# A change to a kernel

A Trainium2 kernel in Tile for eight cores. Each change is traced through the code before it is run; then its result is given, and at the end why.

## The inputs

From the reference program:

~~~python
kernel_name = 'mk_seq_preln_d1_jaxref_r8_926a77'
~~~

The reference program's inputs, by name, type and shape, before any split over the cores:

~~~text
L0_attn_hidden_states: bfloat16 [8, 512, 256]
L0_attn_wq: bfloat16 [256, 256]
L0_attn_wk: bfloat16 [256, 256]
L0_attn_wv: bfloat16 [256, 256]
L0_attn_wo: bfloat16 [256, 256]
L0_attn_rel_pos: bfloat16 [127, 8]
L0_ffn_w_gate_up: bfloat16 [2048, 256]
L0_ffn_w_proj: bfloat16 [256, 1024]
~~~

## The kernel

This version passes the check below.

~~~python
import math
import numpy as np
import ml_dtypes
import concourse.bass as bass
import concourse.tile as tile
from concourse import mybir
F32 = mybir.dt.float32
BF16 = mybir.dt.bfloat16
ALU = mybir.AluOpType
ACT = mybir.ActivationFunctionType
AX = mybir.AxisListType
S = 512
D = 256
NH = 32
HD = 8
NJ = 8
SQ8 = math.sqrt(8.0)
KAPPA = 2.4
BAND = 252
BLOCKS = [(0, 256), (256, 256)]
def input_shard_spec():
    ax = ("core_a", "core_b", "hbm")
    return {
        "L0_attn_hidden_states": (ax, None, None),
        "L0_ffn_w_gate_up": (ax, None),
        "L0_ffn_w_proj": (None, ax),
    }
def _constants():
    bf = np.zeros((128, 2176), np.float32)
    bf[:, 0:128] = np.eye(128)
    bf[:, 128:256] = np.eye(128)[::-1]
    selq = bf[:, 256:384]
    selk = bf[:, 384:512]
    for g in range(4):
        for i in range(8):
            selq[i, 32 * g + 24 + i] = 1.0
            selk[i, 32 * g + 24 + i] = 1.0
        selk[8, 32 * g + 8:32 * g + 16] = -2.0
        selk[8, 32 * g + 16:32 * g + 24] = 1.0
    q = np.arange(512)
    hi = bf[:, 512:1024]
    lo = bf[:, 1024:1536]
    kk = bf[:, 1536:2048]
    kk[8] = 1.0
    for r in range(2):
        for c in range(4):
            hi[4 * r + c] = q < c * 128 - 62
            lo[4 * r + c] = q > c * 128 + 189
            kk[4 * r + c] = (q // 128) == c
    f = np.zeros((128, 388), np.float32)
    j = np.arange(380)
    f[np.clip(252 - j, 0, 126), j] = 1.0
    f[0:4, 380] = 1.0
    f[4:8, 381] = 1.0
    f[:, 382] = np.where((np.arange(128) % 32) // 8 == 1, 0.0, -3e38)
    return bf.astype(ml_dtypes.bfloat16), f
def kernel(tc, ins, outs):
    nc = tc.nc
    x_in = ins["L0_attn_hidden_states"]
    wgu_in = ins["L0_ffn_w_gate_up"]
    wp_in = ins["L0_ffn_w_proj"]
    out = outs[0]
    cbf_np, cf_np = _constants()
    cbf_d = nc.inline_tensor(cbf_np, name="cbf")
    cf_d = nc.inline_tensor(cf_np, name="cf32")
    brow_d = nc.dram_tensor("brow_scratch", [1, 384], BF16)
    P = tc.sbuf_pool(name="persist", bufs=1)
    W = tc.sbuf_pool(name="work", bufs=2)
    EP = tc.sbuf_pool(name="epool", bufs=6)
    PS = tc.psum_pool(name="ps_s", bufs=2)
    PV = tc.psum_pool(name="ps_v", bufs=1)
    PM = tc.psum_pool(name="ps_m", bufs=3)
    with P as pp, W as wk, EP as ep, PS as ps, PV as pv, PM as pm:
        V, A, T, G = nc.vector, nc.scalar, nc.tensor, nc.gpsimd
        x = pp.tile([128, 4, D], BF16, name="x")
        nc.sync.dma_start(out=x[:], in_=x_in[:, :, :].rearrange("o (t p) d -> p (o t) d", p=128))
        cbf = pp.tile([128, 2176], BF16, name="cbf_sb")
        nc.scalar.dma_start(out=cbf[:], in_=cbf_d[:, :])
        wraw = {}
        for n, e in (("wq", nc.sync), ("wk", nc.scalar), ("wv", nc.sync), ("wo", nc.sync)):
            wraw[n] = pp.tile([128, 2, D], BF16, name="raw_" + n)
            e.dma_start(out=wraw[n][:], in_=ins["L0_attn_" + n][:, :].rearrange("(c p) d -> p c d", p=128))
        cf = pp.tile([128, 388], F32, name="cf_sb")
        nc.scalar.dma_start(out=cf[:], in_=cf_d[:, :])
        rp = pp.tile([127, HD], BF16, name="rp")
        nc.scalar.dma_start(out=rp[:], in_=ins["L0_attn_rel_pos"][:, :])
        rp9 = pp.tile([8, 2, HD], BF16, name="rp9")
        rpa = ins["L0_attn_rel_pos"][:, :]
        nc.sync.dma_start(out=rp9[:], in_=bass.AP(rpa.tensor, 0, [[0, 8], [126 * HD, 2], [1, HD]]))
        wg = pp.tile([128, 2, D], BF16, name="wg")
        nc.sync.dma_start(out=wg[:], in_=wgu_in[:, :].rearrange("(c p) d -> p c d", p=128))
        wpj = pp.tile([128, 2, 128], BF16, name="wpj")
        nc.sync.dma_start(out=wpj[:], in_=wp_in[:, :].rearrange("(c p) d -> p c d", p=128))
        ident = cbf[:, 0:128]
        selq = cbf[0:8, 256:384]
        selk = cbf[0:9, 384:512]
        mhi = cbf[0:8, 512:1024]
        mlo = cbf[0:8, 1024:1536]
        krow = cbf[0:9, 1536:2048]
        wqT = pp.tile([128, 2, NJ, 4, 32], BF16, name="wqT")
        wkT = pp.tile([128, 2, NJ, 4, 32], BF16, name="wkT")
        G.memset(wqT[:], 0.0)
        G.memset(wkT[:], 0.0)
        neghalf = pp.tile([128, 4], F32, name="neghalf")
        G.memset(neghalf[:], -0.5)
        vaug = pp.tile([128, 4, NH, 32], BF16, name="vaug")
        G.memset(vaug[:], 0.0)
        G.memset(vaug[:, :, :, 8:9], 1.0)
        ones = pp.tile([128, 1], BF16, name="ones")
        G.memset(ones[:], 1.0)
        def layernorm(src, n, dst, pre):
            st = wk.tile([128, n, 6], F32, name=pre + "st")
            mv = wk.tile([128, n, 2], F32, name=pre + "mv")
            ve = wk.tile([128, n], F32, name=pre + "ve")
            rs = wk.tile([128, n], F32, name=pre + "rs")
            for t in range(n):
                V.bn_stats(out=st[:, t, :], in_=src[:, t, :])
                V.bn_aggr(out=mv[:, t, :], in_=st[:, t, :])
            V.tensor_scalar(out=ve[:], in0=mv[:, :, 1], scalar1=1e-5, scalar2=None, op0=ALU.add)
            G.tensor_tensor(out=rs[:], in0=ve[:], in1=neghalf[:, 0:n], op=ALU.pow)
            for t in range(n):
                V.tensor_scalar(out=dst[:, t, :], in0=src[:, t, :], scalar1=mv[:, t, 0:1],
                                scalar2=rs[:, t:t + 1], op0=ALU.subtract, op1=ALU.mult)
        xn = pp.tile([128, 4, D], BF16, name="xn")
        layernorm(x, 4, xn, "a")
        def wtrans(n, dst):
            p = pm.tile([128, 2, D], BF16, name="m")
            for c in range(2):
                for o in range(2):
                    T.transpose(p[:, c, o * 128:(o + 1) * 128], wraw[n][:, o, c * 128:(c + 1) * 128], ident)
            V.tensor_copy(out=dst, in_=p[:])
        def wtrans_pad(n, dst, offs):
            p = pm.tile([128, 2, D], BF16, name="m")
            for c in range(2):
                for o in range(2):
                    T.transpose(p[:, c, o * 128:(o + 1) * 128], wraw[n][:, o, c * 128:(c + 1) * 128], ident)
            for c in range(2):
                for o in offs:
                    A.copy(out=dst[:, c, :, :, o:o + 8], in_=p[:, c, :].rearrange("p (j g d) -> p j g d", j=NJ, g=4))
        sqs = wk.tile([128, 2, D], F32, name="sqs")
        kn = pp.tile([128, 2], F32, name="kn")
        for c in range(2):
            A.activation(out=sqs[:, c, :], in_=wraw["wk"][:, c, :], func=ACT.Square, accum_out=kn[:, c:c + 1])
        half = pp.tile([128, 2], F32, name="half")
        G.memset(half[:], 0.5)
        G.tensor_tensor(out=kn[:], in0=kn[:], in1=half[:], op=ALU.pow)
        wraw["wqs"] = pp.tile([128, 2, D], BF16, name="raw_wqs")
        for c in range(2):
            V.tensor_scalar(out=wraw["wqs"][:, c, :], in0=wraw["wq"][:, c, :], scalar1=kn[:, c:c + 1], scalar2=KAPPA,
                            op0=ALU.mult, op1=ALU.mult)
        wtrans_pad("wq", wqT, (0,))
        wtrans_pad("wqs", wqT, (8, 16))
        wtrans_pad("wk", wkT, (0,))
        xnT = pp.tile([128, 2, S], BF16, name="xnT")
        xp = pm.tile([128, 2, S], BF16, name="m")
        for t in range(4):
            for c in range(2):
                T.transpose(xp[:, c, t * 128:(t + 1) * 128], xn[:, t, c * 128:(c + 1) * 128], ident)
        V.tensor_copy(out=xnT[:, 0, :], in_=xp[:, 0, :])
        A.copy(out=xnT[:, 1, :], in_=xp[:, 1, :])
        fr = pp.tile([8, 2], F32, name="fr")
        V.tensor_reduce(out=fr[:], in_=rp9[:], axis=AX.X, op=ALU.add)
        V.tensor_scalar(out=fr[:], in0=fr[:], scalar1=SQ8 / HD, scalar2=None, op0=ALU.mult)
        f0 = pp.tile([8, S], F32, name="f0")
        V.tensor_scalar(out=f0[:], in0=mlo, scalar1=fr[:, 0:1], scalar2=None, op0=ALU.mult)
        V.scalar_tensor_tensor(out=f0[:], in0=mhi, scalar=fr[:, 1:2], in1=f0[:], op0=ALU.mult, op1=ALU.add)
        fh = pp.tile([8, S], BF16, name="fh")
        V.tensor_copy(out=fh[:], in_=f0[:])
        fl = pp.tile([8, S], F32, name="fl")
        V.tensor_sub(out=fl[:], in0=f0[:], in1=fh[:])
        V.tensor_scalar(out=fl[:], in0=fl[:], scalar1=cf[0:8, 381:382], scalar2=None, op0=ALU.mult)
        qrow = pp.tile([8, S], BF16, name="qrow")
        V.scalar_tensor_tensor(out=qrow[:], in0=fh[:], scalar=cf[0:8, 380:381], in1=fl[:], op0=ALU.mult, op1=ALU.add)
        r = pp.tile([127, 1], F32, name="r")
        V.tensor_reduce(out=r[:], in_=rp[:], axis=AX.X, op=ALU.add)
        rrow = pm.tile([1, 380], F32, name="m")
        T.matmul(rrow[:], r[:], cf[0:127, 0:380], start=True, stop=True)
        erow = pp.tile([1, 384], BF16, name="erow")
        G.memset(erow[:], 0.0)
        A.activation(out=erow[:, 0:380], in_=rrow[:], func=ACT.Exp, scale=1.0 / HD)
        nc.sync.dma_start(out=brow_d[:, :], in_=erow[:])
        band = pp.tile([128, BAND], BF16, name="band")
        bandr = pp.tile([128, BAND], BF16, name="bandr")
        nc.sync.dma_start(out=bandr[:], in_=bass.AP(brow_d, 0, [[1, 128], [1, BAND]]))
        bandp = pm.tile([128, BAND], F32, name="m")
        T.matmul(bandp[:], cbf[:, 128:256], bandr[:], start=True, stop=True)
        V.tensor_copy(out=band[:], in_=bandp[:])
        qa, ka = [], []
        for j in range(NJ):
            for (lst, w, sel, row, nm) in ((ka, wkT, selk, krow, "ka"), (qa, wqT, selq, qrow[:], "qa")):
                t_ = pp.tile([128, S], BF16, name=f"{nm}{j}")
                p = pm.tile([128, S], F32, name="m")
                for c in range(2):
                    T.matmul(p[:], w[:, c, j, :, :].rearrange("p g d -> p (g d)"), xnT[:, c, :], start=(c == 0), stop=False)
                T.matmul(p[:], sel, row, start=False, stop=True)
                if nm == "qa":
                    V.tensor_scalar(out=t_[:], in0=p[:], scalar1=cf[:, 382:383], scalar2=None, op0=ALU.max)
                else:
                    V.tensor_copy(out=t_[:], in_=p[:])
                lst.append(t_)
            if j == 0:
                wvT = pp.tile([128, 2, D], BF16, name="wvT")
                wtrans("wv", wvT[:])
                for t in range(4):
                    p = pm.tile([128, D], F32, name="m")
                    for c in range(2):
                        T.matmul(p[:], xnT[:, c, t * 128:(t + 1) * 128], wvT[:, c, :], start=(c == 0), stop=(c == 1))
                    V.tensor_copy(out=vaug[:, t, :, 0:8], in_=p[:].rearrange("p (h d) -> p h d", d=8))
        woT = pp.tile([128, 2, D], BF16, name="woT")
        identf = pp.tile([128, 128], F32, name="identf")
        V.tensor_copy(out=identf[:], in_=ident)
        ctxn = pp.tile([128, 4, D], BF16, name="ctxn")
        h1 = pp.tile([128, 4, D], F32, name="h1")
        res = [pp.tile([128, q // 128, D], BF16, name=f"res{b}") for b, (_, q) in enumerate(BLOCKS)]
        wall = pp.tile([128, 8, 768], BF16, name="wall")
        def attention(q0, Q, j):
            ntt = Q // 128
            es = {}
            for gp in range(2):
                for cp in range(2):
                    sp = ps.tile([128, 2, 2, Q], F32, name="s")
                    for cc in range(2):
                        c = cp * 2 + cc
                        for gg in range(2):
                            g = gp * 2 + gg
                            T.matmul(sp[:, gg, cc, :], ka[j][32 * g:32 * g + 32, c * 128:(c + 1) * 128],
                                     qa[j][32 * g:32 * g + 32, q0:q0 + Q], start=True, stop=True,
                                     tile_position=(32 * g, 0))
                    e = ep.tile([128, 2, 2, Q], BF16, name="e")
                    A.activation(out=e[:], in_=sp[:], func=ACT.Exp, scale=1.0 / SQ8)
                    for cc in range(2):
                        c = cp * 2 + cc
                        lo, hi = max(q0, c * 128 - 62), min(q0 + Q, c * 128 + 190)
                        if lo < hi:
                            xo = lo - (c * 128 - 62)
                            V.tensor_tensor(out=e[:, :, cc, lo - q0:hi - q0], in0=e[:, :, cc, lo - q0:hi - q0],
                                            in1=band[:, None, xo:xo + hi - lo].broadcast_to([128, 2, hi - lo]), op=ALU.mult)
                    es[gp, cp] = e
            po = pv.tile([128, Q], F32, name="v")
            for c in range(4):
                for g in range(4):
                    h = 4 * j + g
                    T.matmul(po[32 * g:32 * g + 32, :], vaug[:, c, h, :], es[g // 2, c // 2][:, g % 2, c % 2, :],
                             start=(c == 0), stop=(c == 3), tile_position=(0, 32 * g))
            cu = wk.tile([128, Q], F32, name="cu")
            V.tensor_copy(out=cu[:], in_=po[:])
            pt = pm.tile([128, ntt, 4, 32], F32, name="m")
            for t in range(ntt):
                T.transpose(pt[:, t, :, :].rearrange("p g d -> p (g d)"), cu[:, t * 128:(t + 1) * 128], identf[:])
            rc = wk.tile([128, ntt, 4, 1], F32, name="rc")
            V.reciprocal(out=rc[:], in_=pt[:, :, :, 8:9])
            t0 = q0 // 128
            V.tensor_tensor(out=ctxn[:, t0:t0 + ntt, j * 32:(j + 1) * 32].rearrange("p t (g d) -> p t g d", g=4),
                            in0=pt[:, :, :, 0:8], in1=rc[:].broadcast_to([128, ntt, 4, 8]), op=ALU.mult)
        def quantize():
            pk = pp.tile([128, 768], BF16, name="pk")
            q_ = {}
            for nm, src, n in (("g", wg, 512), ("p", wpj, 256)):
                ng = n // 64
                w3 = src[:].rearrange("p c (g e) -> p (c g) e", e=64)
                sm = wk.tile([128, ng], F32, name="qsm")
                V.tensor_reduce(out=sm[:], in_=w3, axis=AX.X, op=ALU.add, apply_absolute_value=True)
                sc = wk.tile([128, ng], BF16, name="qsc")
                V.tensor_scalar(out=sc[:], in0=sm[:], scalar1=1.0 / 64, scalar2=None, op0=ALU.mult)
                V.tensor_scalar(out=sc[:], in0=sc[:], scalar1=1e-8, scalar2=None, op0=ALU.max)
                hp = wk.tile([128, ng], F32, name="qhp")
                V.tensor_scalar(out=hp[:], in0=sc[:], scalar1=0.5, scalar2=None, op0=ALU.mult)
                hn = wk.tile([128, ng], F32, name="qhn")
                V.tensor_scalar(out=hn[:], in0=sc[:], scalar1=-0.5, scalar2=None, op0=ALU.mult)
                ma = wk.tile([128, ng, 64], BF16, name="qma")
                mb = wk.tile([128, ng, 64], BF16, name="qmb")
                bc = lambda t: t[:].rearrange("p (g o) -> p g o", o=1).broadcast_to([128, ng, 64])
                V.tensor_tensor(out=ma[:], in0=w3, in1=bc(hp), op=ALU.is_gt)
                V.tensor_tensor(out=mb[:], in0=w3, in1=bc(hn), op=ALU.is_lt)
                G.tensor_tensor(out=ma[:], in0=ma[:], in1=mb[:], op=ALU.subtract)
                G.tensor_tensor(out=ma[:], in0=ma[:], in1=bc(sc), op=ALU.mult)
                G.tensor_tensor(out=mb[:], in0=ma[:], in1=w3, op=ALU.subtract)
                wq = wk.tile([128, ng, 64], BF16, name="qw" + nm)
                G.tensor_tensor(out=wq[:], in0=w3, in1=mb[:], op=ALU.add)
                q_[nm] = wq[:].rearrange("p g e -> p (g e)")
            p = pm.tile([128, 768], BF16, name="m")
            for c in range(2):
                for o in range(2):
                    T.transpose(p[:, c * 256 + o * 128:c * 256 + (o + 1) * 128],
                                q_["g"][:, o * 256 + c * 128:o * 256 + (c + 1) * 128], ident)
            for o in range(2):
                T.transpose(p[:, 512 + o * 128:512 + (o + 1) * 128], q_["p"][:, o * 128:(o + 1) * 128], ident)
            V.tensor_copy(out=pk[:], in_=p[:])
            with tc.collective(replica_groups=[list(range(8))], shared_outs=[wall[:]], sems=1) as cc:
                (recv,) = cc.sems
                inc = cc.remote_dma_broadcast_einops(wall[:], pk[:], remote_sem=recv, repeat="R p f -> S p R f")
                cc.wait_inc(recv, inc, acquire=[wall[:]])
        def post(b, q0, Q):
            ntt = Q // 128
            t0 = q0 // 128
            cT = wk.tile([128, 2, Q], BF16, name="cT")
            p = pm.tile([128, 2, Q], BF16, name="m")
            for t in range(ntt):
                for c in range(2):
                    T.transpose(p[:, c, t * 128:(t + 1) * 128], ctxn[:, t0 + t, c * 128:(c + 1) * 128], ident)
            V.tensor_copy(out=cT[:], in_=p[:])
            ao = pm.tile([128, ntt, D], F32, name="m")
            for t in range(ntt):
                for c in range(2):
                    T.matmul(ao[:, t, :], cT[:, c, t * 128:(t + 1) * 128], woT[:, c, :], start=(c == 0), stop=(c == 1))
            hh = h1[:, t0:t0 + ntt, :]
            V.tensor_tensor(out=hh, in0=ao[:], in1=x[:, t0:t0 + ntt, :], op=ALU.add)
            hn = wk.tile([128, ntt, D], BF16, name="hn")
            layernorm(hh, ntt, hn, "b")
            hnT = wk.tile([128, 2, Q], BF16, name="hnT")
            p = pm.tile([128, 2, Q], BF16, name="m")
            for t in range(ntt):
                for c in range(2):
                    T.transpose(p[:, c, t * 128:(t + 1) * 128], hn[:, t, c * 128:(c + 1) * 128], ident)
            V.tensor_copy(out=hnT[:], in_=p[:])
            hT = wk.tile([128, 8, Q], BF16, name="hT")
            hs = wk.tile([128, 8, Q], BF16, name="hs")
            for i in range(8):
                gu = pm.tile([128, 2, Q], F32, name="m")
                for u in range(2):
                    for c in range(2):
                        T.matmul(gu[:, u, :], wall[:, u * 4 + i // 2, c * 256 + (i % 2) * 128:c * 256 + (i % 2) * 128 + 128],
                                 hnT[:, c, :], start=(c == 0), stop=(c == 1))
                th = wk.tile([128, Q], F32, name="th")
                A.activation(out=th[:], in_=gu[:, 0, :], func=ACT.Tanh, scale=0.5)
                a = wk.tile([128, Q], F32, name="aa")
                V.scalar_tensor_tensor(out=a[:], in0=th[:], scalar=1.0, in1=gu[:, 0, :], op0=ALU.add, op1=ALU.mult)
                V.tensor_tensor(out=hT[:, i, :], in0=a[:], in1=gu[:, 1, :], op=ALU.mult)
                G.tensor_tensor(out=hs[:, i, :], in0=hT[:, i, :], in1=hT[:, i, :], op=ALU.mult)
            yp = pm.tile([128, ntt, D], F32, name="m")
            ss = pm.tile([128, ntt], F32, name="m")
            for t in range(ntt):
                for i in range(8):
                    T.matmul(yp[:, t, :], hT[:, i, t * 128:(t + 1) * 128], wall[:, i, 512:768], start=(i == 0), stop=(i == 7))
                for i in range(8):
                    T.matmul(ss[:, t:t + 1], hs[:, i, t * 128:(t + 1) * 128], ones[:], start=(i == 0), stop=(i == 7))
            ms = wk.tile([128, ntt], F32, name="ms")
            V.tensor_scalar(out=ms[:], in0=ss[:], scalar1=1.0 / 1024, scalar2=4 * 1.1920929e-07, op0=ALU.mult, op1=ALU.add)
            rs = wk.tile([128, ntt], F32, name="rs2")
            G.tensor_tensor(out=rs[:], in0=ms[:], in1=neghalf[:, 0:ntt], op=ALU.pow)
            for t in range(ntt):
                V.scalar_tensor_tensor(out=res[b][:, t, :], in0=yp[:, t, :], scalar=rs[:, t:t + 1], in1=hh[:, t, :],
                                       op0=ALU.mult, op1=ALU.add)
            ga = pp.tile([128, 8, ntt * D], BF16, name=f"ga{b}")
            with tc.collective(replica_groups=[list(range(8))], shared_outs=[ga[:]], sems=1) as cc:
                (recv,) = cc.sems
                inc = cc.remote_dma_broadcast_einops(ga[:], res[b][:].rearrange("p t d -> p (t d)"), remote_sem=recv, repeat="R p f -> S p R f")
                cc.wait_inc(recv, inc, acquire=[ga[:]])
            for rr in range(8):
                (nc.sync if rr % 2 else nc.scalar).dma_start(
                    out=out[rr, q0:q0 + Q, :].rearrange("(t p) d -> p t d", p=128),
                    in_=ga[:, rr, :].rearrange("p (t d) -> p t d", d=D))
        for b, (q0, Q) in enumerate(BLOCKS):
            for j in range(NJ):
                attention(q0, Q, j)
            if b == 0:
                quantize()
                wtrans("wo", woT[:])
            post(b, q0, Q)
~~~

## The check

Each version is built for the chip and then run in the instruction-level simulator with its race detector on. The run must end, and the outputs must be finite and agree with the reference within bounds. A version can fail by a data race, a semaphore race, a deadlock, NaN or inf, wrong values, a read of memory that it has not written, or a refusal by the build. The simulator fills memory that was never written with NaN and refuses most reads of bytes that still belong to an earlier tile. Tile gives a tile its slot at its first write; tiles of one tag take their slots in the order in which the code first writes them, while other ready work may be reordered; a deadlock over slots is found when the kernel is built.

## Change 1, to the kernel above

~~~diff
--- before.py
+++ after.py
@@ -9,6 +9,7 @@
 ALU = mybir.AluOpType
 ACT = mybir.ActivationFunctionType
 AX = mybir.AxisListType
+ENG = mybir.EngineType
 S = 512
 D = 256
 NH = 32
@@ -17,7 +18,8 @@
 SQ8 = math.sqrt(8.0)
 KAPPA = 2.4
 BAND = 252
-BLOCKS = [(0, 256), (256, 256)]
+BLOCKS = [(0, 256), (256, 128), (384, 128)]
+GROUP = [list(range(8))]
 def input_shard_spec():
     ax = ("core_a", "core_b", "hbm")
     return {
@@ -26,88 +28,99 @@
         "L0_ffn_w_proj": (None, ax),
     }
 def _constants():
-    bf = np.zeros((128, 2176), np.float32)
-    bf[:, 0:128] = np.eye(128)
-    bf[:, 128:256] = np.eye(128)[::-1]
-    selq = bf[:, 256:384]
-    selk = bf[:, 384:512]
+    q = np.arange(512)
+    rows = np.zeros((9, 2048), np.float32)
     for g in range(4):
         for i in range(8):
-            selq[i, 32 * g + 24 + i] = 1.0
-            selk[i, 32 * g + 24 + i] = 1.0
-        selk[8, 32 * g + 8:32 * g + 16] = -2.0
-        selk[8, 32 * g + 16:32 * g + 24] = 1.0
-    q = np.arange(512)
-    hi = bf[:, 512:1024]
-    lo = bf[:, 1024:1536]
-    kk = bf[:, 1536:2048]
-    kk[8] = 1.0
+            rows[i, 32 * g + 24 + i] = 1.0
+            rows[i, 128 + 32 * g + 24 + i] = 1.0
+        rows[8, 128 + 32 * g + 8:128 + 32 * g + 16] = -2.0
+        rows[8, 128 + 32 * g + 16:128 + 32 * g + 24] = 1.0
+    rows[8, 1280:1792] = 1.0
     for r in range(2):
         for c in range(4):
-            hi[4 * r + c] = q < c * 128 - 62
-            lo[4 * r + c] = q > c * 128 + 189
-            kk[4 * r + c] = (q // 128) == c
+            rows[4 * r + c, 256:768] = q < c * 128 - 62
+            rows[4 * r + c, 768:1280] = q > c * 128 + 189
+            rows[4 * r + c, 1280:1792] = (q // 128) == c
+    eye = np.concatenate([np.eye(128), np.eye(128)[::-1]], axis=1)
     f = np.zeros((128, 388), np.float32)
+    f[0:4, 0] = 1.0
+    f[4:8, 1] = 1.0
+    f[:, 2] = np.where((np.arange(128) % 32) // 8 == 1, 0.0, -3e38)
+    f[:, 3] = -0.5
+    f[:, 4] = 0.5
     j = np.arange(380)
-    f[np.clip(252 - j, 0, 126), j] = 1.0
-    f[0:4, 380] = 1.0
-    f[4:8, 381] = 1.0
-    f[:, 382] = np.where((np.arange(128) % 32) // 8 == 1, 0.0, -3e38)
-    return bf.astype(ml_dtypes.bfloat16), f
+    f[np.clip(252 - j, 0, 126), 8 + j] = 1.0
+    bf = ml_dtypes.bfloat16
+    return rows.astype(bf), eye.astype(bf), f
 def kernel(tc, ins, outs):
     nc = tc.nc
+    V, A, T, G = nc.vector, nc.scalar, nc.tensor, nc.gpsimd
     x_in = ins["L0_attn_hidden_states"]
-    wgu_in = ins["L0_ffn_w_gate_up"]
-    wp_in = ins["L0_ffn_w_proj"]
     out = outs[0]
-    cbf_np, cf_np = _constants()
-    cbf_d = nc.inline_tensor(cbf_np, name="cbf")
+    rows_np, eye_np, cf_np = _constants()
+    rows_d = nc.inline_tensor(rows_np, name="crows")
+    eye_d = nc.inline_tensor(eye_np, name="ceye")
     cf_d = nc.inline_tensor(cf_np, name="cf32")
     brow_d = nc.dram_tensor("brow_scratch", [1, 384], BF16)
-    P = tc.sbuf_pool(name="persist", bufs=1)
-    W = tc.sbuf_pool(name="work", bufs=2)
-    EP = tc.sbuf_pool(name="epool", bufs=6)
-    PS = tc.psum_pool(name="ps_s", bufs=2)
-    PV = tc.psum_pool(name="ps_v", bufs=1)
-    PM = tc.psum_pool(name="ps_m", bufs=3)
-    with P as pp, W as wk, EP as ep, PS as ps, PV as pv, PM as pm:
-        V, A, T, G = nc.vector, nc.scalar, nc.tensor, nc.gpsimd
+    with (
+        tc.sbuf_pool(name="persist", bufs=1) as pp,
+        tc.sbuf_pool(name="work", bufs=2) as wk,
+        tc.sbuf_pool(name="epool", bufs=12) as ep,
+        tc.psum_pool(name="ps_s", bufs=2) as ps,
+        tc.psum_pool(name="ps_v", bufs=1) as pv,
+        tc.psum_pool(name="ps_m", bufs=3) as pm,
+        tc.manual_schedule(engines={ENG.PE}),
+    ):
         x = pp.tile([128, 4, D], BF16, name="x")
-        nc.sync.dma_start(out=x[:], in_=x_in[:, :, :].rearrange("o (t p) d -> p (o t) d", p=128))
-        cbf = pp.tile([128, 2176], BF16, name="cbf_sb")
-        nc.scalar.dma_start(out=cbf[:], in_=cbf_d[:, :])
+        for h in range(2):
+            nc.sync.dma_start(out=x[:, 2 * h:2 * h + 2, :],
+                              in_=x_in[0, 256 * h:256 * h + 256, :].rearrange("(t p) d -> p t d", p=128))
         wraw = {}
-        for n, e in (("wq", nc.sync), ("wk", nc.scalar), ("wv", nc.sync), ("wo", nc.sync)):
+        def load_w(n, e):
             wraw[n] = pp.tile([128, 2, D], BF16, name="raw_" + n)
             e.dma_start(out=wraw[n][:], in_=ins["L0_attn_" + n][:, :].rearrange("(c p) d -> p c d", p=128))
+        load_w("wk", nc.scalar)
+        eye = pp.tile([128, 256], BF16, name="eye")
+        nc.scalar.dma_start(out=eye[:], in_=eye_d[:, :])
+        load_w("wq", nc.sync)
         cf = pp.tile([128, 388], F32, name="cf_sb")
-        nc.scalar.dma_start(out=cf[:], in_=cf_d[:, :])
+        nc.scalar.dma_start(out=cf[:, 0:8], in_=cf_d[:, 0:8])
         rp = pp.tile([127, HD], BF16, name="rp")
-        nc.scalar.dma_start(out=rp[:], in_=ins["L0_attn_rel_pos"][:, :])
+        nc.sync.dma_start(out=rp[:], in_=ins["L0_attn_rel_pos"][:, :])
+        rows = pp.tile([9, 2048], BF16, name="rows")
+        nc.scalar.dma_start(out=rows[:], in_=rows_d[:, :])
         rp9 = pp.tile([8, 2, HD], BF16, name="rp9")
         rpa = ins["L0_attn_rel_pos"][:, :]
         nc.sync.dma_start(out=rp9[:], in_=bass.AP(rpa.tensor, 0, [[0, 8], [126 * HD, 2], [1, HD]]))
+        nc.scalar.dma_start(out=cf[:, 8:388], in_=cf_d[:, 8:388])
+        load_w("wv", nc.sync)
+        load_w("wo", nc.sync)
         wg = pp.tile([128, 2, D], BF16, name="wg")
-        nc.sync.dma_start(out=wg[:], in_=wgu_in[:, :].rearrange("(c p) d -> p c d", p=128))
+        nc.sync.dma_start(out=wg[:], in_=ins["L0_ffn_w_gate_up"][:, :].rearrange("(c p) d -> p c d", p=128))
         wpj = pp.tile([128, 2, 128], BF16, name="wpj")
-        nc.sync.dma_start(out=wpj[:], in_=wp_in[:, :].rearrange("(c p) d -> p c d", p=128))
-        ident = cbf[:, 0:128]
-        selq = cbf[0:8, 256:384]
-        selk = cbf[0:9, 384:512]
-        mhi = cbf[0:8, 512:1024]
-        mlo = cbf[0:8, 1024:1536]
-        krow = cbf[0:9, 1536:2048]
+        nc.sync.dma_start(out=wpj[:], in_=ins["L0_ffn_w_proj"][:, :].rearrange("(c p) d -> p c d", p=128))
+        ident = eye[:, 0:128]
+        flip = eye[:, 128:256]
+        selq, selk = rows[0:8, 0:128], rows[0:9, 128:256]
+        mhi, mlo, krow = rows[0:8, 256:768], rows[0:8, 768:1280], rows[0:9, 1280:1792]
+        lim = cf[:, 2:3]
+        wz = pp.tile([128, 512], BF16, name="wz")
+        V.memset(wz[:], 0.0)
+        def warm(n):
+            for _ in range(n):
+                p = pv.tile([128, 512], F32, name="v")
+                T.matmul(p[:], wz[:, 0:128], wz[:], start=True, stop=True)
+        warm(6)
         wqT = pp.tile([128, 2, NJ, 4, 32], BF16, name="wqT")
         wkT = pp.tile([128, 2, NJ, 4, 32], BF16, name="wkT")
-        G.memset(wqT[:], 0.0)
-        G.memset(wkT[:], 0.0)
+        V.memset(wkT[:].bitcast(F32), 0.0)
+        V.memset(wqT[:].bitcast(F32), 0.0)
         neghalf = pp.tile([128, 4], F32, name="neghalf")
         G.memset(neghalf[:], -0.5)
+        half = pp.tile([128, 2], F32, name="half")
+        G.memset(half[:], 0.5)
         vaug = pp.tile([128, 4, NH, 32], BF16, name="vaug")
-        G.memset(vaug[:], 0.0)
-        G.memset(vaug[:, :, :, 8:9], 1.0)
-        ones = pp.tile([128, 1], BF16, name="ones")
-        G.memset(ones[:], 1.0)
         def layernorm(src, n, dst, pre):
             st = wk.tile([128, n, 6], F32, name=pre + "st")
             mv = wk.tile([128, n, 2], F32, name=pre + "mv")
@@ -121,43 +134,43 @@
             for t in range(n):
                 V.tensor_scalar(out=dst[:, t, :], in0=src[:, t, :], scalar1=mv[:, t, 0:1],
                                 scalar2=rs[:, t:t + 1], op0=ALU.subtract, op1=ALU.mult)
-        xn = pp.tile([128, 4, D], BF16, name="xn")
-        layernorm(x, 4, xn, "a")
-        def wtrans(n, dst):
+        def wtrans(src, dst):
             p = pm.tile([128, 2, D], BF16, name="m")
             for c in range(2):
                 for o in range(2):
-                    T.transpose(p[:, c, o * 128:(o + 1) * 128], wraw[n][:, o, c * 128:(c + 1) * 128], ident)
+                    T.transpose(p[:, c, o * 128:(o + 1) * 128], src[:, o, c * 128:(c + 1) * 128], ident)
             V.tensor_copy(out=dst, in_=p[:])
-        def wtrans_pad(n, dst, offs):
+        def wtrans_pad(src, dst, offs):
             p = pm.tile([128, 2, D], BF16, name="m")
             for c in range(2):
                 for o in range(2):
-                    T.transpose(p[:, c, o * 128:(o + 1) * 128], wraw[n][:, o, c * 128:(c + 1) * 128], ident)
-            for c in range(2):
-                for o in offs:
-                    A.copy(out=dst[:, c, :, :, o:o + 8], in_=p[:, c, :].rearrange("p (j g d) -> p j g d", j=NJ, g=4))
+                    T.transpose(p[:, c, o * 128:(o + 1) * 128], src[:, o, c * 128:(c + 1) * 128], ident)
+            for o in offs:
+                A.copy(out=dst[:, :, :, :, o:o + 8].rearrange("p c j g d -> p (c j g) d"),
+                       in_=p[:].rearrange("p c (n d) -> p (c n) d", d=8))
         sqs = wk.tile([128, 2, D], F32, name="sqs")
         kn = pp.tile([128, 2], F32, name="kn")
         for c in range(2):
             A.activation(out=sqs[:, c, :], in_=wraw["wk"][:, c, :], func=ACT.Square, accum_out=kn[:, c:c + 1])
-        half = pp.tile([128, 2], F32, name="half")
-        G.memset(half[:], 0.5)
+        xn = pp.tile([128, 4, D], BF16, name="xn")
         G.tensor_tensor(out=kn[:], in0=kn[:], in1=half[:], op=ALU.pow)
-        wraw["wqs"] = pp.tile([128, 2, D], BF16, name="raw_wqs")
+        layernorm(x[:, 0:2, :], 2, xn[:, 0:2, :], "a")
+        wqs = pp.tile([128, 2, D], BF16, name="raw_wqs")
         for c in range(2):
-            V.tensor_scalar(out=wraw["wqs"][:, c, :], in0=wraw["wq"][:, c, :], scalar1=kn[:, c:c + 1], scalar2=KAPPA,
+            V.tensor_scalar(out=wqs[:, c, :], in0=wraw["wq"][:, c, :], scalar1=kn[:, c:c + 1], scalar2=KAPPA,
                             op0=ALU.mult, op1=ALU.mult)
-        wtrans_pad("wq", wqT, (0,))
-        wtrans_pad("wqs", wqT, (8, 16))
-        wtrans_pad("wk", wkT, (0,))
+        wtrans_pad(wraw["wk"], wkT, (0,))
+        wtrans_pad(wraw["wq"], wqT, (0,))
+        warm(4)
+        wtrans_pad(wqs, wqT, (8, 16))
+        layernorm(x[:, 2:4, :], 2, xn[:, 2:4, :], "a")
         xnT = pp.tile([128, 2, S], BF16, name="xnT")
-        xp = pm.tile([128, 2, S], BF16, name="m")
-        for t in range(4):
-            for c in range(2):
-                T.transpose(xp[:, c, t * 128:(t + 1) * 128], xn[:, t, c * 128:(c + 1) * 128], ident)
-        V.tensor_copy(out=xnT[:, 0, :], in_=xp[:, 0, :])
-        A.copy(out=xnT[:, 1, :], in_=xp[:, 1, :])
+        def xtrans(h):
+            xp = pm.tile([128, 2, 256], BF16, name="m")
+            for t in range(2):
+                for c in range(2):
+                    T.transpose(xp[:, c, t * 128:(t + 1) * 128], xn[:, 2 * h + t, c * 128:(c + 1) * 128], ident)
+            V.tensor_copy(out=xnT[:, :, 256 * h:256 * h + 256], in_=xp[:])
         fr = pp.tile([8, 2], F32, name="fr")
         V.tensor_reduce(out=fr[:], in_=rp9[:], axis=AX.X, op=ALU.add)
         V.tensor_scalar(out=fr[:], in0=fr[:], scalar1=SQ8 / HD, scalar2=None, op0=ALU.mult)
@@ -168,92 +181,113 @@
         V.tensor_copy(out=fh[:], in_=f0[:])
         fl = pp.tile([8, S], F32, name="fl")
         V.tensor_sub(out=fl[:], in0=f0[:], in1=fh[:])
-        V.tensor_scalar(out=fl[:], in0=fl[:], scalar1=cf[0:8, 381:382], scalar2=None, op0=ALU.mult)
+        V.tensor_scalar(out=fl[:], in0=fl[:], scalar1=cf[0:8, 1:2], scalar2=None, op0=ALU.mult)
         qrow = pp.tile([8, S], BF16, name="qrow")
-        V.scalar_tensor_tensor(out=qrow[:], in0=fh[:], scalar=cf[0:8, 380:381], in1=fl[:], op0=ALU.mult, op1=ALU.add)
-        r = pp.tile([127, 1], F32, name="r")
-        V.tensor_reduce(out=r[:], in_=rp[:], axis=AX.X, op=ALU.add)
-        rrow = pm.tile([1, 380], F32, name="m")
-        T.matmul(rrow[:], r[:], cf[0:127, 0:380], start=True, stop=True)
-        erow = pp.tile([1, 384], BF16, name="erow")
-        G.memset(erow[:], 0.0)
-        A.activation(out=erow[:, 0:380], in_=rrow[:], func=ACT.Exp, scale=1.0 / HD)
-        nc.sync.dma_start(out=brow_d[:, :], in_=erow[:])
+        V.scalar_tensor_tensor(out=qrow[:], in0=fh[:], scalar=cf[0:8, 0:1], in1=fl[:], op0=ALU.mult, op1=ALU.add)
+        kconst = pp.tile([128, S], BF16, name="kconst")
+        qconst = pp.tile([128, S], BF16, name="qconst")
+        p = pm.tile([128, S], F32, name="m")
+        T.matmul(p[:], selk, krow, start=True, stop=True)
+        A.copy(out=kconst[:], in_=p[:])
+        xtrans(0)
+        p = pm.tile([128, S], F32, name="m")
+        T.matmul(p[:], selq, qrow[:], start=True, stop=True)
+        A.copy(out=qconst[:], in_=p[:])
+        qa = [pp.tile([128, S], BF16, name=f"qa{j}") for j in range(NJ)]
+        ka = [pp.tile([128, S], BF16, name=f"ka{j}") for j in range(NJ)]
+        def proj(j, isq, lo, n):
+            w = (wqT if isq else wkT)
+            p = pm.tile([128, n], F32, name="m")
+            for c in range(2):
+                T.matmul(p[:], w[:, c, j, :, :].rearrange("p g d -> p (g d)"), xnT[:, c, lo:lo + n],
+                         start=(c == 0), stop=(c == 1))
+            if isq:
+                V.scalar_tensor_tensor(out=qa[j][:, lo:lo + n], in0=p[:], scalar=lim, in1=qconst[:, lo:lo + n],
+                                       op0=ALU.max, op1=ALU.add)
+            else:
+                V.tensor_tensor(out=ka[j][:, lo:lo + n], in0=p[:], in1=kconst[:, lo:lo + n], op=ALU.add)
         band = pp.tile([128, BAND], BF16, name="band")
-        bandr = pp.tile([128, BAND], BF16, name="bandr")
-        nc.sync.dma_start(out=bandr[:], in_=bass.AP(brow_d, 0, [[1, 128], [1, BAND]]))
-        bandp = pm.tile([128, BAND], F32, name="m")
-        T.matmul(bandp[:], cbf[:, 128:256], bandr[:], start=True, stop=True)
-        V.tensor_copy(out=band[:], in_=bandp[:])
-        qa, ka = [], []
-        for j in range(NJ):
-            for (lst, w, sel, row, nm) in ((ka, wkT, selk, krow, "ka"), (qa, wqT, selq, qrow[:], "qa")):
-                t_ = pp.tile([128, S], BF16, name=f"{nm}{j}")
-                p = pm.tile([128, S], F32, name="m")
-                for c in range(2):
-                    T.matmul(p[:], w[:, c, j, :, :].rearrange("p g d -> p (g d)"), xnT[:, c, :], start=(c == 0), stop=False)
-                T.matmul(p[:], sel, row, start=False, stop=True)
-                if nm == "qa":
-                    V.tensor_scalar(out=t_[:], in0=p[:], scalar1=cf[:, 382:383], scalar2=None, op0=ALU.max)
-                else:
-                    V.tensor_copy(out=t_[:], in_=p[:])
-                lst.append(t_)
-            if j == 0:
-                wvT = pp.tile([128, 2, D], BF16, name="wvT")
-                wtrans("wv", wvT[:])
-                for t in range(4):
-                    p = pm.tile([128, D], F32, name="m")
-                    for c in range(2):
-                        T.matmul(p[:], xnT[:, c, t * 128:(t + 1) * 128], wvT[:, c, :], start=(c == 0), stop=(c == 1))
-                    V.tensor_copy(out=vaug[:, t, :, 0:8], in_=p[:].rearrange("p (h d) -> p h d", d=8))
+        wvT = pp.tile([128, 2, D], BF16, name="wvT")
         woT = pp.tile([128, 2, D], BF16, name="woT")
         identf = pp.tile([128, 128], F32, name="identf")
-        V.tensor_copy(out=identf[:], in_=ident)
+        ones = pp.tile([128, 1], BF16, name="ones")
         ctxn = pp.tile([128, 4, D], BF16, name="ctxn")
         h1 = pp.tile([128, 4, D], F32, name="h1")
-        res = [pp.tile([128, q // 128, D], BF16, name=f"res{b}") for b, (_, q) in enumerate(BLOCKS)]
         wall = pp.tile([128, 8, 768], BF16, name="wall")
-        def attention(q0, Q, j):
-            ntt = Q // 128
-            es = {}
-            for gp in range(2):
-                for cp in range(2):
-                    sp = ps.tile([128, 2, 2, Q], F32, name="s")
-                    for cc in range(2):
-                        c = cp * 2 + cc
-                        for gg in range(2):
-                            g = gp * 2 + gg
-                            T.matmul(sp[:, gg, cc, :], ka[j][32 * g:32 * g + 32, c * 128:(c + 1) * 128],
-                                     qa[j][32 * g:32 * g + 32, q0:q0 + Q], start=True, stop=True,
-                                     tile_position=(32 * g, 0))
-                    e = ep.tile([128, 2, 2, Q], BF16, name="e")
-                    A.activation(out=e[:], in_=sp[:], func=ACT.Exp, scale=1.0 / SQ8)
-                    for cc in range(2):
-                        c = cp * 2 + cc
-                        lo, hi = max(q0, c * 128 - 62), min(q0 + Q, c * 128 + 190)
-                        if lo < hi:
-                            xo = lo - (c * 128 - 62)
-                            V.tensor_tensor(out=e[:, :, cc, lo - q0:hi - q0], in0=e[:, :, cc, lo - q0:hi - q0],
-                                            in1=band[:, None, xo:xo + hi - lo].broadcast_to([128, 2, hi - lo]), op=ALU.mult)
-                    es[gp, cp] = e
-            po = pv.tile([128, Q], F32, name="v")
-            for c in range(4):
-                for g in range(4):
-                    h = 4 * j + g
-                    T.matmul(po[32 * g:32 * g + 32, :], vaug[:, c, h, :], es[g // 2, c // 2][:, g % 2, c % 2, :],
-                             start=(c == 0), stop=(c == 3), tile_position=(0, 32 * g))
-            cu = wk.tile([128, Q], F32, name="cu")
-            V.tensor_copy(out=cu[:], in_=po[:])
+        def band_setup():
+            r = pp.tile([127, 1], F32, name="r")
+            V.tensor_reduce(out=r[:], in_=rp[:], axis=AX.X, op=ALU.add)
+            rrow = pm.tile([1, 380], F32, name="m")
+            T.matmul(rrow[:], r[:], cf[0:127, 8:388], start=True, stop=True)
+            erow = pp.tile([1, 384], BF16, name="erow")
+            G.memset(erow[:], 0.0)
+            A.activation(out=erow[:, 0:380], in_=rrow[:], func=ACT.Exp, scale=1.0 / HD)
+            nc.sync.dma_start(out=brow_d[:, :], in_=erow[:])
+            bandr = pp.tile([128, BAND], BF16, name="bandr")
+            nc.sync.dma_start(out=bandr[:], in_=bass.AP(brow_d, 0, [[1, 128], [1, BAND]]))
+            return bandr
+        bandr = band_setup()
+        def vproj(t):
+            p = pm.tile([128, D], F32, name="m")
+            for c in range(2):
+                T.matmul(p[:], xnT[:, c, t * 128:(t + 1) * 128], wvT[:, c, :], start=(c == 0), stop=(c == 1))
+            V.tensor_copy(out=vaug[:, t, :, 0:8], in_=p[:].rearrange("p (h d) -> p h d", d=8))
+        class Grp:
+            pass
+        groups, units = [], []
+        for b, (q0, Q) in enumerate(BLOCKS):
+            for j in range(NJ):
+                g = Grp()
+                g.b, g.q0, g.Q, g.j, g.es = b, q0, Q, j, {}
+                groups.append(g)
+                nch = 512 // Q
+                for cp in range(4 // nch):
+                    for gp in range(2):
+                        units.append((g, gp, [cp * nch + k for k in range(nch)]))
+                g.last = len(units)
+        stiles = {}
+        def qk(u):
+            g, gp, cs = units[u]
+            sp = ps.tile([128, 2, len(cs), g.Q], F32, name="s")
+            for ci, c in enumerate(cs):
+                for gg in range(2):
+                    h = gp * 2 + gg
+                    T.matmul(sp[:, gg, ci, :], ka[g.j][32 * h:32 * h + 32, c * 128:(c + 1) * 128],
+                             qa[g.j][32 * h:32 * h + 32, g.q0:g.q0 + g.Q], start=True, stop=True,
+                             tile_position=(32 * h, 0))
+            stiles[u] = sp
+        def expu(u):
+            g, gp, cs = units[u]
+            e = ep.tile([128, 2, len(cs), g.Q], BF16, name="e")
+            A.activation(out=e[:], in_=stiles.pop(u)[:], func=ACT.Exp, scale=1.0 / SQ8)
+            for ci, c in enumerate(cs):
+                lo, hi = max(g.q0, c * 128 - 62), min(g.q0 + g.Q, c * 128 + 190)
+                if lo < hi:
+                    xo = lo - (c * 128 - 62)
+                    ee = e[:, :, ci, lo - g.q0:hi - g.q0]
+                    V.tensor_tensor(out=ee, in0=ee, in1=band[:, None, xo:xo + hi - lo].broadcast_to([128, 2, hi - lo]),
+                                    op=ALU.mult)
+                g.es[gp, c] = (e, ci)
+        def pvc(g, c):
+            if c == 0:
+                g.po = pv.tile([128, g.Q], F32, name="v")
+            for hh in range(4):
+                e, ci = g.es[hh // 2, c]
+                T.matmul(g.po[32 * hh:32 * hh + 32, :], vaug[:, c, 4 * g.j + hh, :], e[:, hh % 2, ci, :],
+                         start=(c == 0), stop=(c == 3), tile_position=(0, 32 * hh))
+            if c == 3:
+                g.cu = wk.tile([128, g.Q], F32, name="cu")
+                V.tensor_copy(out=g.cu[:], in_=g.po[:])
+        def ctx(g):
+            ntt, t0 = g.Q // 128, g.q0 // 128
             pt = pm.tile([128, ntt, 4, 32], F32, name="m")
             for t in range(ntt):
-                T.transpose(pt[:, t, :, :].rearrange("p g d -> p (g d)"), cu[:, t * 128:(t + 1) * 128], identf[:])
+                T.transpose(pt[:, t, :, :].rearrange("p g d -> p (g d)"), g.cu[:, t * 128:(t + 1) * 128], identf[:])
             rc = wk.tile([128, ntt, 4, 1], F32, name="rc")
             V.reciprocal(out=rc[:], in_=pt[:, :, :, 8:9])
-            t0 = q0 // 128
-            V.tensor_tensor(out=ctxn[:, t0:t0 + ntt, j * 32:(j + 1) * 32].rearrange("p t (g d) -> p t g d", g=4),
+            V.tensor_tensor(out=ctxn[:, t0:t0 + ntt, g.j * 32:(g.j + 1) * 32].rearrange("p t (g d) -> p t g d", g=4),
                             in0=pt[:, :, :, 0:8], in1=rc[:].broadcast_to([128, ntt, 4, 8]), op=ALU.mult)
-        def quantize():
-            pk = pp.tile([128, 768], BF16, name="pk")
+        def quant_a():
             q_ = {}
             for nm, src, n in (("g", wg, 512), ("p", wpj, 256)):
                 ng = n // 64
@@ -278,6 +312,9 @@
                 wq = wk.tile([128, ng, 64], BF16, name="qw" + nm)
                 G.tensor_tensor(out=wq[:], in0=w3, in1=mb[:], op=ALU.add)
                 q_[nm] = wq[:].rearrange("p g e -> p (g e)")
+            return q_
+        def quant_b(q_):
+            pk = pp.tile([128, 768], BF16, name="pk")
             p = pm.tile([128, 768], BF16, name="m")
             for c in range(2):
                 for o in range(2):
@@ -286,19 +323,20 @@
             for o in range(2):
                 T.transpose(p[:, 512 + o * 128:512 + (o + 1) * 128], q_["p"][:, o * 128:(o + 1) * 128], ident)
             V.tensor_copy(out=pk[:], in_=p[:])
-            with tc.collective(replica_groups=[list(range(8))], shared_outs=[wall[:]], sems=1) as cc:
+            with tc.collective(replica_groups=GROUP, shared_outs=[wall[:]], sems=1) as cc:
                 (recv,) = cc.sems
                 inc = cc.remote_dma_broadcast_einops(wall[:], pk[:], remote_sem=recv, repeat="R p f -> S p R f")
                 cc.wait_inc(recv, inc, acquire=[wall[:]])
-        def post(b, q0, Q):
-            ntt = Q // 128
-            t0 = q0 // 128
+        def post(b):
+            q0, Q = BLOCKS[b]
+            ntt, t0 = Q // 128, q0 // 128
             cT = wk.tile([128, 2, Q], BF16, name="cT")
             p = pm.tile([128, 2, Q], BF16, name="m")
             for t in range(ntt):
                 for c in range(2):
                     T.transpose(p[:, c, t * 128:(t + 1) * 128], ctxn[:, t0 + t, c * 128:(c + 1) * 128], ident)
             V.tensor_copy(out=cT[:], in_=p[:])
+            yield
             ao = pm.tile([128, ntt, D], F32, name="m")
             for t in range(ntt):
                 for c in range(2):
@@ -307,12 +345,15 @@
             V.tensor_tensor(out=hh, in0=ao[:], in1=x[:, t0:t0 + ntt, :], op=ALU.add)
             hn = wk.tile([128, ntt, D], BF16, name="hn")
             layernorm(hh, ntt, hn, "b")
+            for _ in range(3):
+                yield
             hnT = wk.tile([128, 2, Q], BF16, name="hnT")
             p = pm.tile([128, 2, Q], BF16, name="m")
             for t in range(ntt):
                 for c in range(2):
                     T.transpose(p[:, c, t * 128:(t + 1) * 128], hn[:, t, c * 128:(c + 1) * 128], ident)
             V.tensor_copy(out=hnT[:], in_=p[:])
+            yield
             hT = wk.tile([128, 8, Q], BF16, name="hT")
             hs = wk.tile([128, 8, Q], BF16, name="hs")
             for i in range(8):
@@ -327,33 +368,116 @@
                 V.scalar_tensor_tensor(out=a[:], in0=th[:], scalar=1.0, in1=gu[:, 0, :], op0=ALU.add, op1=ALU.mult)
                 V.tensor_tensor(out=hT[:, i, :], in0=a[:], in1=gu[:, 1, :], op=ALU.mult)
                 G.tensor_tensor(out=hs[:, i, :], in0=hT[:, i, :], in1=hT[:, i, :], op=ALU.mult)
+                yield
             yp = pm.tile([128, ntt, D], F32, name="m")
             ss = pm.tile([128, ntt], F32, name="m")
             for t in range(ntt):
                 for i in range(8):
                     T.matmul(yp[:, t, :], hT[:, i, t * 128:(t + 1) * 128], wall[:, i, 512:768], start=(i == 0), stop=(i == 7))
+                yield
                 for i in range(8):
                     T.matmul(ss[:, t:t + 1], hs[:, i, t * 128:(t + 1) * 128], ones[:], start=(i == 0), stop=(i == 7))
+                yield
             ms = wk.tile([128, ntt], F32, name="ms")
             V.tensor_scalar(out=ms[:], in0=ss[:], scalar1=1.0 / 1024, scalar2=4 * 1.1920929e-07, op0=ALU.mult, op1=ALU.add)
             rs = wk.tile([128, ntt], F32, name="rs2")
             G.tensor_tensor(out=rs[:], in0=ms[:], in1=neghalf[:, 0:ntt], op=ALU.pow)
-            for t in range(ntt):
-                V.scalar_tensor_tensor(out=res[b][:, t, :], in0=yp[:, t, :], scalar=rs[:, t:t + 1], in1=hh[:, t, :],
+            res = pp.tile([128, ntt * D], BF16, name=f"res{b}")
+            for t in range(ntt):
+                V.scalar_tensor_tensor(out=res[:, t * D:(t + 1) * D], in0=yp[:, t, :], scalar=rs[:, t:t + 1], in1=hh[:, t, :],
                                        op0=ALU.mult, op1=ALU.add)
             ga = pp.tile([128, 8, ntt * D], BF16, name=f"ga{b}")
-            with tc.collective(replica_groups=[list(range(8))], shared_outs=[ga[:]], sems=1) as cc:
+            with tc.collective(replica_groups=GROUP, shared_outs=[ga[:]], sems=1) as cc:
                 (recv,) = cc.sems
-                inc = cc.remote_dma_broadcast_einops(ga[:], res[b][:].rearrange("p t d -> p (t d)"), remote_sem=recv, repeat="R p f -> S p R f")
+                inc = cc.remote_dma_broadcast_einops(ga[:], res[:], remote_sem=recv, repeat="R p f -> S p R f")
                 cc.wait_inc(recv, inc, acquire=[ga[:]])
-            for rr in range(8):
-                (nc.sync if rr % 2 else nc.scalar).dma_start(
-                    out=out[rr, q0:q0 + Q, :].rearrange("(t p) d -> p t d", p=128),
-                    in_=ga[:, rr, :].rearrange("p (t d) -> p t d", d=D))
-        for b, (q0, Q) in enumerate(BLOCKS):
-            for j in range(NJ):
-                attention(q0, Q, j)
-            if b == 0:
-                quantize()
-                wtrans("wo", woT[:])
-            post(b, q0, Q)
+            for t in range(ntt):
+                nc.sync.dma_start(
+                    out=out[:, q0 + t * 128:q0 + (t + 1) * 128, :].rearrange("r p d -> p r d"),
+                    in_=ga[:, :, t * D:(t + 1) * D])
+        def early():
+            vaugf = vaug[:].rearrange("p t h d -> p (t h d)").bitcast(F32)
+            G.memset(vaugf, 0.0)
+            G.memset(vaug[:, :, :, 8:9], 1.0)
+            G.memset(ones[:], 1.0)
+            V.tensor_copy(out=identf[:], in_=ident)
+            bandp = pm.tile([128, BAND], F32, name="m")
+            T.matmul(bandp[:], flip, bandr[:], start=True, stop=True)
+            V.tensor_copy(out=band[:], in_=bandp[:])
+            wtrans(wraw["wv"], wvT[:])
+            yield
+            for t in range(4):
+                vproj(t)
+                yield
+        def qkproj():
+            for j in range(1, NJ):
+                proj(j, False, 0, 512)
+                yield
+                proj(j, True, 0, 512)
+                yield
+        def ffn_weights():
+            q_ = quant_a()
+            for _ in range(6):
+                yield
+            quant_b(q_)
+            yield
+            wtrans(wraw["wo"], woT[:])
+            yield
+        proj(0, False, 0, 256)
+        proj(0, True, 0, 256)
+        xtrans(1)
+        qk(0)
+        qk(1)
+        proj(0, False, 256, 256)
+        proj(0, True, 256, 256)
+        fill = [early(), qkproj()]
+        pend = []
+        posts = []
+        def pull(q):
+            while q:
+                try:
+                    next(q[0])
+                    return True
+                except StopIteration:
+                    q.pop(0)
+            return False
+        later = []
+        def flush():
+            while later:
+                g = later.pop(0)
+                ctx(g)
+                if g.j == NJ - 1:
+                    posts.append(post(g.b))
+        NU = len(units)
+        for u in range(NU):
+            g, gp, cs = units[u]
+            expu(u)
+            if u == 0:
+                pull(fill)
+            if g.b == 0:
+                pull(fill)
+                if g.j == 0:
+                    pull(fill)
+                    pull(fill)
+            if g.b == 0 and g.j == 2 and u == g.last - 4:
+                fill.append(ffn_weights())
+            flush()
+            if pend:
+                pend.pop(0)()
+            if g.b > 0:
+                pull(posts)
+            if u + 2 < NU:
+                qk(u + 2)
+            if u + 1 == g.last:
+                if g.Q == 256:
+                    pend.extend([lambda g=g, c=c: pvc(g, c) for c in range(3)])
+                    pend.append(lambda g=g: (pvc(g, 3), later.append(g)))
+                else:
+                    pend.append(lambda g=g: (pvc(g, 0), pvc(g, 1)))
+                    pend.append(lambda g=g: (pvc(g, 2), pvc(g, 3), later.append(g)))
+        while pend:
+            pend.pop(0)()
+            flush()
+        flush()
+        while pull(fill) or pull(posts):
+            pass
~~~

### Trace

1. Hunks in order.
- Header: `ENG`, `GROUP`; `BLOCKS` becomes (0,256), (256,128), (384,128).
- `_constants`: `rows` [9,2048], `eye` [128,256], `f` with scalars in columns 0..4 and the one-hot table in 8..387.
- Pools: `epool` 6 to 12 slots; `manual_schedule` on PE; the PSUM pools keep their counts.
- Loads: `x` in halves, `cf` in two column ranges, `rows`, `eye`. `warm` uses tag "v".
- Memsets of `wqT`/`wkT` through an F32 view; those of `vaug` and `ones` leave this place.
- Layernorm in halves; `wtrans_pad` merged copies; `xtrans(h)`.
- `kconst`/`qconst` replace the third accumulating matmul; `proj` adds them.
- `band` is only allocated; its matmul and copy leave. `band_setup` keeps the DRAM round trip.
- Attention becomes units: `qk`, `expu`, `pvc`, `ctx`. `quant_a/b` are split and `post` is a generator.
- Output DMAs go by t. New generators are `early`, `qkproj`, `ffn_weights`, followed by the driver loop.

2. Constants. `selk = rows[0:9, 128:256]` gets rows 0..7 and row 8 (-2, 1), as before. `krow = rows[0:9, 1280:1792]` has row 8 equal to 1 and rows 0..7 the block indicator. `mhi` 256:768 and `mlo` 768:1280 match the writes. `cf[0:8, 0:1]`, `1:2` and `lim = cf[:, 2:3]` match f columns 0, 1, 2. `cf[0:127, 8:388]` is 380 columns, the width of `rrow`. Every read lies inside a loaded range.

3. Is max-then-add the same function? Before: max(p + selq·qrow, lim). `selq` is nonzero only in rows 24..31 of each 32, where lim is -3e38; in rows 8..15 lim is 0 and qconst is 0. So `op0=ALU.max, op1=ALU.add` gives the same value. `kconst` holds small integers and `qconst` holds already-bf16 `qrow` values, so both copies are exact. The math closes.

4. PSUM space. "s": [128,2,2,256] F32 is 4 KiB, two banks; with Q=128, nch = 512//128 = 4, [128,2,4,128] is again 4 KiB. Two slots make 4 banks, "v" one (`warm` is 512 F32, 2 KiB), "m" three. The total is 8, which fits. Row tiles: `sp[:, gg, ci, :]` strides gg by 2 KiB in both shapes, so the two row tiles of one unit write different banks. The Trainium skill's PSUM page warns of two row tiles in one bank; these do not share one.

5. Accumulation in `po`. The four heads write quadrants 32*hh, each with start at c == 0. The skill's PSUM page makes the cleared zero region one bank by the written quadrants, so starting one head does not clear another's bits. Steps c=1..3 come from `pend` in order, and the next group's c=0 takes the single "v" slot only after the `cu` copy. This closes.

6. Before the loop: `proj(0, False, 0, 256)` and `proj(0, True, 0, 256)` need `xnT[:, :, 0:256]`, written by `xtrans(0)`. `qk(0)`: unit 0 is j=0, gp=0, cs=[0,1]; it reads `ka[0]` columns 0..255 and `qa[0]` 0..255, both written. `qk(1)` is gp=1 with the same columns. `qk(2)` reads chunks 2 and 3, and `proj(0, False, 256, 256)` is written before the loop. This closes.

7. Loop, first trip. `fill = [early(), qkproj()]` only makes generator objects; no body runs before `next(q[0])` in `pull`. With u=0 the first call is `expu(0)`: `e` gets its exp from `stiles.pop(0)`, and then for ci=0, c=0: lo = max(0, -62) = 0, hi = min(256, 190) = 190, so `lo < hi` holds and xo = 62. The instruction reads `in1=band[:, None, xo:xo + hi - lo]`, columns 62..251 of `band`.

8. Who has written `band` by then? The search covers each line naming it. `band = pp.tile([128, BAND], BF16, name="band")` is an allocation only. `bandr = band_setup()` fills `erow`, `brow_d` and `bandr`, a different tile. The sole write is `V.tensor_copy(out=band[:], in_=bandp[:])` in `early`, before its first yield.

9. Does anything pull `early` earlier? The calls before the loop are `proj`, `xtrans`, `qk`, `proj`; none calls `pull`. Inside the loop the text is `expu(u)`, then `if u == 0: pull(fill)`. The first pull therefore follows `expu(0)`. Its special u == 0 condition supplies `band` in time for u=1 and not for u=0.

10. Can scheduling repair the order? Dependencies come from the access history in issued order: the read in `expu(0)` sees no earlier writer of `band`, and the later copy becomes a write after a read, which waits for the reader. Also a tile takes its slot at its first write, and here the read precedes that write. So no schedule gives unit 0 defined band values. In c=1, lo = max(0, 66) = 66, hi = 256 and xo = 0, so a second read of 190 columns has the same defect.

11. Other generator timing, briefly. `vaug` is memset in the first step of `early`, then `vproj` writes it: u=0 makes four pulls (the setup step and vproj 0..2), u=1 three (vproj 3, ka1, qa1). `qk(4)`, first use of j=1, is issued at u=2; the first `pvc` runs at u=4. Both are in time. `qkproj` has 14 steps: 2 at u=1, 3 each at u=2 and u=3, one per trip from u=4 to u=9. `ffn_weights` is appended at u = 12-4 = 8 and starts at u=10, finishing well before u=32.

12. Does a slot cycle arise with PE in fixed order? `post(0)` starts at u=36, when `ctx` of the last block-0 group has run. It holds `yp` and `ss` over yields, leaving one "m" slot for `pt`, which frees after its `ctxn` write. Slots come from a free pool, so this closes. `ep`: the pend backlog is four entries in blocks of 128, about five to eight live `e` tiles of 12. This closes too.

13. The collectives keep one recv semaphore each and `acquire` over the whole destination; `ga[:, :, t * D:(t + 1) * D]` matches the [p, t d] layout of `res`. Output rows q0 + t*128 are each covered once. No fault is found here.

14. Weighing. The certain and earliest fault is unit 0's multiply by `band`, traced before the tile's only write. The forecast is a read of never-written memory, either caught as a tile without a slot or met at run time. NaN downstream would be only a consequence of that read; a build-time stop for the same read is the other way it could be reported.

Verdict before the run: it reads memory that it has not written, or goes out of bounds (chance of passing: 4 in 100).

### Result

The version read memory that it had not written, or went out of bounds.

~~~text
concourse.bass_interp.WorkerFailure: Worker process crashed during simulation: 1 (exit code 1), 2 (exit code 1), 3 (exit code 1), 4 (exit code 1), 5 (exit code 1), 6 (exit code 1), 7 (exit code 1), 8 (exit code 1)
Worker 1 raised RuntimeError: Attempt to read data for sbuf tensor band_267 (id: 60) accessed memory that's uninitialized
(The other workers' errors are in this exception's `raised`, and on stderr.)
~~~

## Trying a fix

Steps 7 to 9 of the trace found this fault. Worker 1's message names `band_267` (id: 60) as uninitialized: it is the tile that unit 0's multiply reads. The repair puts the first step of `early` ahead of `expu(0)`; the pull placed after it is the fault.

~~~diff
--- before.py
+++ after.py
@@ -452,7 +452,7 @@
         for u in range(NU):
             g, gp, cs = units[u]
-            expu(u)
             if u == 0:
                 pull(fill)
+            expu(u)
             if g.b == 0:
                 pull(fill)
~~~

The setup step of `early` now writes `band` before unit 0's multiply. `expu` issues no TensorE work, so the fixed PE order, the pull counts and the order of PSUM tiles stay the same. `vaug`, `ones`, `identf` and `woT` are also written before their first readers. The remaining risk is a fault the crash hid, perhaps in the fourth collective or the interleaved posts; values should agree. Chance of passing: 88 in 100.

The patched version passed the check.

The run confirms that the printed swap closes the fault: the patched version passes, though it was not run on a chip. It cures the fault, since `band` is now written before unit 0 reads it, and TensorE's code order stays as it was. It gives up tracing unit 0's exp and multiply ahead of the whole setup step. Another place would be one `pull(fill)` just before the loop instead of the one under `if u == 0:`, which gives the same order.

## Why change 1 failed

The rule that decides the case is the check's own: a VectorE read of SBUF memory that was never written, such as this multiply's read of `band`, is refused. Dependencies follow the accesses in code order, so a write traced later can only wait for the read and cannot supply it. Before the change the copy into `band` stood ahead of every `attention` call, which protected the multiply.

A chip would be harmed, by the code: unit 0's probabilities would be multiplied by whatever bytes lay there (not run).

The trace in hindsight. The forecast was right. Step 9 decided it, with step 8's finding of the sole write; both hold.

Step 12's "`post(0)` starts at u=36" also holds. Block 0 has 8 groups of 4 units, so its last unit is u=31. Its four `pvc` entries pop at u=32 to 35, `flush` at u=36 runs `ctx` and appends the post, and `pull(posts)` follows in that trip.

The message settles step 14's doubt: the read was refused in simulation, not at build. That the failing version got past the build also bears out step 12's finding of no slot cycle. The value and collective arguments of steps 3, 5 and 13 had to wait for the patched version's pass.

To carry over. When setup writes move into a lazily pulled Python generator, find the first `next` that runs each write and check that it is traced before the first instruction reading that tile, starting with the loop's first trip.
